# A change to a kernel

A Trainium2 kernel in raw Bass. Each change is traced through the code before it is run; then its result is given, and at the end why.

## The inputs

The reference program's inputs, by name, type and shape:

~~~text
L0_attn_x: float32 [16, 256, 128]
L0_attn_W_el: float32 [128, 24]
L0_attn_b_el: float32 [24]
L0_attn_W_le: float32 [24, 128]
L0_attn_b_le: float32 [128]
L0_ffn_router_w: float32 [64, 128]
L0_ffn_e_bias: float32 [64]
L0_ffn_Wg: float32 [64, 128, 64]
L0_ffn_Wu: float32 [64, 128, 64]
L0_ffn_Wd: float32 [64, 64, 128]
L0_ffn_SWg: float32 [128, 128]
L0_ffn_SWu: float32 [128, 128]
L0_ffn_SWd: float32 [128, 128]
~~~

## The kernel

This version passes the check below. Parts that the changes do not touch are left out, as marked.

~~~python
from contextlib import ExitStack
import concourse.bass as bass
from concourse import mybir
ALU = mybir.AluOpType
ACT = mybir.ActivationFunctionType
AX = mybir.AxisListType
F32 = mybir.dt.float32
F32R = mybir.dt.float32r
BF16 = mybir.dt.bfloat16
I32 = mybir.dt.int32
P = 128
D = 128
CODE = 24
CHECK = 12
NE = 64
NG = 8
GE = NE // NG
TOPG = 4
DI = 64
PAIR = 2
NPAIR = NE // PAIR
SCALE = 2.5
LN_EPS = 1e-5
FD_EPS = 1e-10
SCALES = (2, 4, 8, 16, 32)
BIG = 3.0e38
SIG_HALF = 2.0 ** -24
BIT = 16
C_IDENT = 0
C_DFT = 128
C_HB = 256
C_WB = 384
C_IOTA = 576
C_KA = 640
C_KA2 = 641
C_EIDX = 642
C_ONE = 643
C_LX = 644
C_NRM = 649
C_NEGT = 654
C_PAT = 655
NCONST = 656
K_FOLD = 0
K_TRI = 128
K_LEVEL_OF = 256
K_LEVEL = 310
K_LATER = 339
K_ID = 371
K_CODE = 403
K_PACK = 404
K_UP = 408
NSORT = 536
FIRST = ((0, 1), (0, 1), (0, 1), (0, 1))
SECOND = ((2, 3, 4), (2, 3, 4), (2, 3, 4), (2, 3, 4))
PA = 5
LV = NPAIR - PA + 1
X_COEF = D + 4
XW = X_COEF + NE
NS = 4
def recurrent_block_kernel(nc, x, const, sort_const, w_el, wle_pad, bel_col, router_t, e_bias, wgu, wd, shared, out):
    T = x.shape[0]
    NT = T // P
    NCH = 4
    CT = NT // NCH
    RT = NT // 2
    QT = NT // 4
    BLK = 512
    TB = BLK // P
    NB = T // BLK
    HB = NB // 2
    SEG = 2 * BLK
    ST = SEG // P
    LAG = 3
    x_rows = x.rearrange("(p j) e -> p (j e)", j=NT)
    out_rows = out.rearrange("(p j) e -> p (j e)", j=NT)
    coef_dram = nc.dram_tensor("coef_by_expert", [NE, T], F32).ap()
    rows_dram = nc.dram_tensor("rows_sorted", [T, XW], F32).ap()
    rank_dram = nc.dram_tensor("coef_by_rank_sorted", [NE + PAIR, T], F32).ap()
    moe_dram = nc.dram_tensor("moe_rows", [T, D], F32).ap()
    moe_rows = moe_dram.rearrange("(p j) e -> p (j e)", j=NT)
    with ExitStack() as ctx:
        def sb(name, shape, dt=F32):
            return ctx.enter_context(nc.sbuf_tensor(name, shape, dt))
        def sem(name):
            return ctx.enter_context(nc.semaphore(name))
        gu_ps = ctx.enter_context(nc.psum_tensor("gu_ps", [P, 4, BLK], F32))
        y_ps = ctx.enter_context(nc.psum_tensor("y_ps", [P, 4, BLK], F32))
        def shared_place(tensors):
            with ExitStack() as until:
                return [until.enter_context(nc.sbuf_tensor(n, s, dt)) for n, s, dt in tensors]
        (x_sb,) = shared_place([("x_sb", [P, NT * D], F32)])
        xs_h = [sb(f"xs_h{b}", [P, SEG], F32R) for b in range(2)]
        xs_l = [sb(f"xs_l{b}", [P, SEG], F32R) for b in range(2)]
        masked = x_sb[:, 0:RT * NE].rearrange("p (t e) -> p t e", e=NE)
        taken = x_sb[:, RT * NE:2 * RT * NE].rearrange("p (t e) -> p t e", e=NE)
        blk = x_sb[0:1, 2 * RT * NE:2 * RT * NE + SCALES[-1] ** 2]
        n_b, n_g = NE - PAIR * PA, LV + 1
        level_of = x_sb[:, 0:NT * n_b].rearrange("p (j r) -> p j r", r=n_b)
        picked = x_sb[:, 0:NT * LV].rearrange("p (j b) -> p j b", b=LV)
        reach = x_sb[:, NT * n_b:NT * (n_b + n_g)].rearrange("p (j b) -> p j b", b=n_g)
        ahead = x_sb[:, NT * (n_b + n_g):NT * (n_b + n_g + NT)].rearrange("p (j i) -> p j i", i=NT)
        cst = sb("cst", [P, NCONST])
        srt = sb("srt", [P, NSORT])
        wel_sb = sb("wel_sb", [P, CODE])
        bel_sb = sb("bel_sb", [P, 1])
        bel_t = sb("bel_t", [P, 1])
        rt_sb = sb("rt_sb", [P, NE])
        eb_sb = sb("eb_sb", [P, NE])
        bn6 = sb("bn6", [P, NT, 6])
        mv = sb("mv", [P, NT, 2])
        std = sb("std", [P, NT])
        rstd = sb("rstd", [P, NT])
        xc = sb("xc", [P, NT, XW])
        xh = sb("xh", [P, T], F32R)
        xl = sb("xl", [P, T], F32R)
        flat = xc[:, :, :].rearrange("p j e -> p (j e)")
        xr = [flat[:, b * ST * X_COEF:(b + 1) * ST * X_COEF].rearrange("p (t e) -> p t e", e=X_COEF) for b in range(2)]
        xr_coef = [flat[:, 2 * ST * X_COEF + b * ST * NE:2 * ST * X_COEF + (b + 1) * ST * NE] for b in range(2)]
        yr = flat[:, 2 * ST * XW:2 * ST * XW + SEG]
        moe_back = flat[:, 0:T]
        gt = [flat[:, T + b * BLK:T + (b + 1) * BLK] for b in range(2)]
        nmr = sb("nmr", [P, NT])
        ext = sb("ext", [P, 2, NT])
        mm2 = sb("mm2", [P, 2])
        mmr = sb("mmr", [P, 2])
        den = sb("den", [1, 2])
        sums = sb("sums", [1, 8])
        mean = sb("mean", [1, 8])
        cnt = sb("cnt", [1, 8])
        lns = sb("lns", [1, 8])
        dimc = sb("dimc", [P, 2])
        ang = sb("ang", [P, 16])
        cel = sb("cel", [P, CODE])
        hb_bf = sb("hb_bf", [P, P], BF16)
# ... lines 135 to 198 left out
        WP = 3 * D
# ... lines 200 to 297 left out
        coef_s_ready = sem("coef_s_ready")
        coef_s_out = sem("coef_s_out")
        xs_h_ready = sem("xs_h_ready")
        xs_ready = sem("xs_ready")
        ids_ready = sem("ids_ready")
        misc_full = sem("misc_full")
        raw_a_in = [sem(f"raw_a_in{b}") for b in range(2)]
        wa_h_ready = sem("wa_h_ready")
        wa_l_ready = sem("wa_l_ready")
        cb_a_in = [sem(f"cb_a_in{b}") for b in range(3)]
        raw_gu_in = [sem(f"raw_gu_in{b}") for b in range(2)]
        raw_wd_in = [sem(f"raw_wd_in{b}") for b in range(2)]
        gu_h_ready = sem("gu_h_ready")
        gu_l_ready = sem("gu_l_ready")
        wd_h_ready = sem("wd_h_ready")
        wd_l_ready = sem("wd_l_ready")
        cb_s_in = [sem(f"cb_s_in{b}") for b in range(2)]
        gu_ready = sem("gu_ready")
        silu_ready = sem("silu_ready")
        sgc_ready = sem("sgc_ready")
        h_ready = sem("h_ready")
        hh_ready = sem("hh_ready")
        hl_ready = sem("hl_ready")
        down_done = sem("down_done")
        y_free = sem("y_free")
        yr_ready = [sem(f"yr_ready{b}") for b in range(2)]
        yr_out = [sem(f"yr_out{b}") for b in range(2)]
        x_again = sem("x_again")
        moe_in = [sem(f"moe_in{s}") for s in range(NS)]
        summed = sem("summed")
        sum_ready = sem("sum_ready")
        gate_ready = sem("gate_ready")
        gs_ready = sem("gs_ready")
        res_ready = sem("res_ready")
        res_out = [sem(f"res_out{i}") for i in range(4)]
        block = ctx.enter_context(nc.Block())
        listing = y_ps[:, 3, :]
        extremes_t = y_ps[0:1, 0, 0:2 * P].rearrange("p (i n) -> p i n", i=2)
        S_BANK = (2, 3, 0, 1, 0, 1, 2, 3)
        g_bank = gu_ps[:, 0, :]
        misc = gu_ps[:, 3, :]
        def y_bank(b):
            return gu_ps[:, 1 + b, :]
        def u_bank(q):
            return y_ps[:, q, :]
        RANK_BANK = (gu_ps[:, 1, :], gu_ps[:, 2, :], gu_ps[:, 3, :], y_ps[:, 2, :])
        def tile(buf, j):
            return buf[:, j * D:(j + 1) * D]
        def xn_tile(j):
            return xc[:, j, 0:D]
        def columns(s, b):
            return slice(s * SEG + b * BLK, s * SEG + (b + 1) * BLK)
        def block_columns(k):
            return slice(k * BLK, (k + 1) * BLK)
        first_units = [(s, b, p) for s in range(NS) for p in (None, *FIRST[s]) for b in range(2)]
        second_units = [(s, b, p) for s in range(NS) for p in SECOND[s] for b in range(2)]
        N1, N2 = len(first_units), len(second_units)
        begin_1 = [first_units.index((s, 0, None)) for s in range(NS)] + [N1]
        begin_2 = [second_units.index((s, 0, SECOND[s][0])) for s in range(NS)] + [N2]
        cb_uses = [(1, s, p) for s in range(NS) for p in FIRST[s]] + [(2, s, p) for s in range(NS) for p in SECOND[s]]
        cb_use = {what: a for a, what in enumerate(cb_uses)}
        n_uses_1 = sum(len(FIRST[s]) for s in range(NS))
        def weigher(n):
            if first_units[n][2] is None:
                return None
            return "pool" if n < 4 or n >= N1 - 2 else "dve"
        def weighed(n):
            return sum(weigher(i) == "pool" for i in range(n + 1))
        BEHIND = N1 - weighed(N1 - 1)
        LAST_DVE = 8
        turns = [("coef", 0), ("x", 0, 0), ("x", 0, 1)]
        for s in range(NS):
            if s + 1 < NS:
                turns += [("coef", s + 1), ("x", s + 1, 0), ("x", s + 1, 1)]
            if s > 0:
                turns += [("y", s - 1, 0), ("y", s - 1, 1)]
        turns += [("y", NS - 1, 0), ("y", NS - 1, 1)]
        for k in range(0, NB, 2):
            turns += [("add", k), ("add", k + 1), ("back", k), ("back", k + 1)]
        turn = {what: i for i, what in enumerate(turns)}
        ADD_AT = (12, 13, 16, 17, 21, 22)
        BACK_AT = (14, 15, 19, 20)
        def segments(eng):
            packed = eng.value_load(depths[0:1, 0:1], min_val=0, max_val=32 ** NS - 1)
            doubles = [eng.snap(packed // 32 ** s % 32 // 2 + 1, min_val=1, max_val=16) for s in range(NS)]
            first = [N1]
            for s in range(NS):
                first.append(eng.snap(doubles[s] * 4 + first[s], min_val=N1 + 4, max_val=N1 + 4 * 16 * (s + 1)))
            return first, doubles
        def later_doubles(eng, first, doubles, body):
            with eng.Fori(1, 17, 4) as begin:
                with eng.If(begin < doubles):
                    with eng.Fori(begin, begin + 4) as i:
                        with eng.If(i < doubles):
                            body(eng.snap(i * 4 + first, min_val=N1 + 4, max_val=N1 + 4 * 80))
        @block.sync
        def _(sp):
            w = TB * D
            for g in range(NB):
                sp.dma_start(x_sb[:, g * w:(g + 1) * w], x_rows[:, g * w:(g + 1) * w]).then_inc(x_in[g], 16)
                if g == 5:
                    sp.dma_start(cst[:, :], const).then_inc(cst_in, 16)
                    sp.dma_start(rt_sb[:, :], router_t).then_inc(rt_in, 16)
            for dst, src in ((wel_sb, w_el), (wle_sb, wle_pad), (bel_sb, bel_col), (sraw, shared)):
                sp.dma_start(dst[:, :], src).then_inc(small_in, 16)
            sp.dma_start(eb_sb[:, :], e_bias.to_broadcast([P, NE])).then_inc(small_in, 16)
            sp.dma_start(srt[:, :], sort_const).then_inc(srt_in, 16)
            sp.wait_ge(zero_ready, 1)
            sp.dma_start(rank_dram[NE:NE + PAIR, :].rearrange("r (q n) -> (r q) n", n=NE), zeros[:, :])\
              .then_inc(zero_rows_out, 16)
            by_tile = coef_dram.rearrange("e (c t a p) -> e c t a p", c=NCH, a=2, p=P)
            for c in range(NCH):
                sp.wait_ge(coeft_ready, c + 1)
                for a in range(2):
                    sp.dma_start(by_tile[:, c, :, a, :],
                                 coef_t[a * NE:(a + 1) * NE, c, :].rearrange("e (t p) -> e t p", p=P)
                                 ).then_inc(coeft_out[c], 16)
            sp.wait_ge(order_ready, 1)
            def experts(k):
                both = sp.value_load(order[0:1, k:k + 1], min_val=0, max_val=NE * NE - 1)
                return [sp.snap(both % NE, min_val=0, max_val=NE - 1), sp.snap(both // NE, min_val=0, max_val=NE - 1)]
            def load_a_weights(i, chosen):
                to = raw_a[i % 2]
                gate_up = to[:, 0:2 * D].rearrange("p (what m i) -> p m what i", what=2, m=PAIR)
                for m, e in enumerate(chosen):
                    pick = bass.ds(e, 1)
                    sp.dma_start(gate_up[:, m], wgu[pick].rearrange("a h w i -> (a h) w i")).then_inc(raw_a_in[i % 2], 16)
                    sp.dma_start(to[m * DI:(m + 1) * DI, 2 * D:3 * D],
                                 wd[pick].rearrange("a i h -> (a i) h")).then_inc(raw_a_in[i % 2], 16)
            def load_a_coefs(a, chosen, s):
                for m, e in enumerate(chosen):
                    sp.dma_start(cb_a[a % 3][m * DI:(m + 1) * DI, :],
                                 coef_dram[bass.ds(e, 1), s * SEG:(s + 1) * SEG].to_broadcast([DI, SEG])
                                 ).then_inc(cb_a_in[a % 3], 16)
            def load_gate_up(chosen, b):
                for m, e in enumerate(chosen):
                    sp.dma_start(raw_gu[b][:, m * D:(m + 1) * D],
                                 wgu[bass.ds(e, 1)].rearrange("a h w i -> (a h) (w i)")).then_inc(raw_gu_in[b], 16)
            def load_down(chosen, b):
                for m, e in enumerate(chosen):
                    sp.dma_start(raw_wd[b][m:P:PAIR, :],
                                 wd[bass.ds(e, 1)].rearrange("a i h -> (a i) h")).then_inc(raw_wd_in[b], 16)
            def load_s_coefs(s, j):
                k = PA + j
                sp.dma_start(cb_s[j % 2],
                             rank_dram[PAIR * k:PAIR * (k + 1), s * SEG:(s + 1) * SEG].unsqueeze(0)
                             .to_broadcast([DI, PAIR, SEG])).then_inc(cb_s_in[j % 2], 16)
            def first_done(a):
                _, s, p = cb_uses[a]
                return first_units.index((s, 1, p)) + 1
            def coefs_of_use(a):
                _, s, p = cb_uses[a]
                if a >= 3:
                    sp.wait_ge(h_ready, first_done(a - 3))
                load_a_coefs(a, chosen[p], s)
            chosen = [experts(0)]
            load_a_weights(0, chosen[0])
            for c in range(NCH):
                sp.wait_ge(coeft_out[c], 32)
            coefs_of_use(0)
            chosen.append(experts(1))
            load_a_weights(1, chosen[1])
# ... lines 460 to 479 left out
            def load_segment(s):
                if s >= 2:
                    sp.wait_ge(ids_ready, s - 1)
                rows = rows_dram[s * SEG:(s + 1) * SEG].rearrange("(p t) e -> p t e", t=ST)
                sp.dma_start(xr_coef[s % 2].rearrange("p (t e) -> p t e", e=NE), rows[:, :, X_COEF:XW]
                             ).then_inc(xr_in[s % 2], 16)
                sp.dma_start(xr[s % 2], rows[:, :, 0:X_COEF]).then_inc(xr_in[s % 2], 16)
            def store_coefs(s):
                sp.wait_ge(coef_s_ready, s + 1)
                for a in range(2):
                    sp.dma_start(rank_by_tile[:, s, :, a, :],
                                 coef_s[a * NE:(a + 1) * NE, :].rearrange("r (i p) -> r i p", p=P)).then_inc(coef_s_out, 16)
# ... lines 492 to 498 left out
            def segment(s):
                n0 = first[s]
                def use(j):
                    if s > 0 or j >= 2:
                        sp.wait_ge(sgc_ready, n0 + (2 * j - BEHIND - 2))
                    load_s_coefs(s, j)
                def use_down(j, chosen):
                    if s > 0 or j >= 2:
                        sp.wait_ge(wd_l_ready, n0 + (2 * j - N1 - 2))
                    load_down(chosen, j % 2)
                def gate_up(j, chosen):
                    if s > 0 or j >= 2:
                        sp.wait_ge(gu_l_ready, n0 + (2 * j - N1 - 2))
                    load_gate_up(chosen, j % 2)
                def double(i, even):
                    if s > 0 or i > 0:
                        odd = experts(PA + 2 * i + 1)
                        gate_up(2 * i + 1, odd)
                    else:
                        odd = second
                    if i == 0:
# ... lines 520 to 525 left out
                    if 2 * i + 2 < NPAIR - PA:
# ... lines 527 to 532 left out
                        with sp.Else():
                            gate_up(2 * i + 2, begin)
                            use(2 * i + 1)
                            use_down(2 * i + 1, odd)
                    else:
                        gate_up(2 * i + 2, begin)
                        use(2 * i + 1)
                        use_down(2 * i + 1, odd)
                double(0, begin)
            for s in range(NS):
# ... lines 543 to 547 left out
                segment(s)
            end = first[NS]
            sp.wait_ge(gu_l_ready, end - N1)
            load_gate_up(second, 1)
            def later_b_coefs(p):
                _, s, i = cb_uses[n_uses_1 + p]
                done = 2 * (p - 3) + 2
                if done <= LAST_DVE:
                    sp.wait_ge(h_ready, end + done)
                else:
                    sp.wait_ge(sgc_ready, end + (done - LAST_DVE - BEHIND))
                load_a_coefs(n_uses_1 + p, chosen[i], s)
            def store(k):
                sp.wait_ge(res_ready, k + 1)
                sp.dma_start(out_rows[:, block_columns(k)], res[k % 4]).then_inc(res_out[k % 4], 16)
            later_b_coefs(3)
            sp.wait_ge(gu_ready, 2 * end)
            for k in range(NB):
                sp.dma_start(x_sb[:, block_columns(k)], x_rows[:, block_columns(k)]).then_inc(x_again, 16)
# ... lines 567 to 581 left out
        def _(pe):
            def mm3(out_ap, lhs, rhs, start=True):
                (lh, ll), (rh, rl) = lhs, rhs
                pe.matmul(out_ap, ll, rh, start=start, stop=False, skip_group_check=True)
                pe.matmul(out_ap, lh, rl, start=False, stop=False, skip_group_check=True)
                return pe.matmul(out_ap, lh, rh, start=False, stop=True, skip_group_check=True)
            pe.wait_ge(cst_in, 16)
            def transposes(g):
                pe.wait_ge(xn_dve_ready, g + 1)
                pe.wait_ge(xn_act_ready, g + 1)
                if g >= 4:
                    pe.wait_ge(xfull_ready, g - 3)
                for t in range(TB):
                    last = pe.transpose(gu_ps[:, g % 4, t * P:(t + 1) * P], xn_tile(g * TB + t), ident)
                last.then_inc(xt_ready, 1)
            def logits(g):
                pe.wait_ge(xl_ready, g + 1)
                if g == 0:
                    pe.wait_ge(rt_l_ready, 1)
                for t in range(TB):
                    j = g * TB + t
                    at = j % CT * NE
                    last = mm3(y_ps[:, j // CT, at:at + NE], (tile(xh, j), tile(xl, j)), (rt_h[:, :], rt_l[:, :]))
                last.then_inc(logit_ready, 1)
# ... lines 606 to 625 left out
            def turn_coefs(c):
                pe.wait_ge(score_ready, c + 1)
                for t in range(CT // 2):
                    j = c * CT + 2 * t
                    last = pe.transpose(y_ps[:, c, t * P:(t + 1) * P],
                                        coef[:, j:j + 2, :].rearrange("p t e -> p (t e)"), ident)
                last.then_inc(coeft_ps_ready, 1)
# ... lines 633 to 657 left out
            def count_uses():
                pe.wait_ge(coeft_ready, NCH)
                pe.wait_ge(srt_in, 16)
                for c in range(NCH):
                    last = pe.matmul(listing[:, 0:1], srt[:, K_FOLD:K_FOLD + P], uses[:, c:c + 1], start=(c == 0),
                                     stop=(c == NCH - 1))
                last.then_inc(used_ps_ready, 1)
            def spread_keys():
                pe.wait_ge(key_ready, 1)
                pe.transpose(listing[:, NE:2 * NE], ukey[0:NE, 0:1].to_broadcast([NE, P]), ident[0:NE, 0:NE])\
                  .then_inc(row_ready, 1)
            def list_experts():
                pe.wait_ge(place_ready, 1)
                pe.matmul(listing[0:1, 2 * NE:3 * NE], cst[0:NE, C_EIDX:C_EIDX + 1], place[0:NE, 0:NE],
                          start=True, stop=True).then_inc(order_ps_ready, 1)
            def rank_coefs(c):
                for t in range(CT // 2):
                    last = pe.matmul(RANK_BANK[c][:, t * P:(t + 1) * P], coef_t[:, c, t * P:(t + 1) * P], place[:, :],
                                     start=True, stop=True)
                last.then_inc(by_rank_ps_ready, 1)
            pe.wait_ge(circ_l_ready, 1)
            pe.wait_ge(wle_l_ready, 1)
            def filtered(g):
                at = slice(g * BLK, (g + 1) * BLK)
                if g == 2:
                    pe.wait_ge(pat_ready, 2)
                if 4 <= g < 6:
                    pe.wait_ge(s_ready, g - 1)
                mm3(gu_ps[:, S_BANK[g], :], (circ_h[:, :], circ_l[:, :]), (xh[:, at], xl[:, at]))
            def decoded(g):
                q, c = g // 2, g % 2
                o = gu_ps[:, S_BANK[g], :]
                if g < 2:
                    pe.wait_ge(corr_ready, c + 1)
                cc = corr[:, c * BLK:(c + 1) * BLK]
                pe.matmul(o, wle_l[:, q * D:(q + 1) * D], cc, start=False, stop=False, skip_group_check=True)
                pe.matmul(o, wle_h[:, q * D:(q + 1) * D], cc, start=False, stop=True,
                          skip_group_check=True).then_inc(s_ps_ready, 1)
# ... lines 696 to 714 left out
            def parts(h, l):
                return (h[:, 0:2 * D], l[:, 0:2 * D]), (h[:, 2 * D:3 * D], l[:, 2 * D:3 * D])
            SHARED = parts(sw_h, sw_l)
            A = [parts(wa_h[i], wa_l[i]) for i in range(3)]
            GU = [(gu_h[b], gu_l[b]) for b in range(2)]
            WD = [(wd_h[b][:, :], wd_l[b][:, :]) for b in range(2)]
            def gate_up(n, w, moving, at, q):
                if not (isinstance(n, int) and n == 0):
                    pe.wait_ge(silu_ready, n)
                (wh, wl), (mh, ml) = w, moving
                for what, to in ((0, g_bank), (1, u_bank(q))):
                    mine = slice(what * D, (what + 1) * D)
                    mm3(to, (wh[:, mine], wl[:, mine]), (mh[:, at], ml[:, at])).then_inc(gu_ready, 1)
            def down(n, w, q, b, first_of=None):
                pe.wait_ge(hl_ready, n + 1)
                if first_of and first_of > 2 * NS:
                    pe.wait_ge(summed, 2 * (first_of - 2 * NS) + b - 1)
                elif first_of:
                    pe.wait_ge(y_free, 2 * first_of + b - 1)
                mm3(y_bank(b), w, (hh[q], hl[q]), start=first_of is not None).then_inc(down_done, 1)
            def to_misc(what):
# ... lines 736 to 744 left out
                elif kind == "add":
                    pe.wait_ge(sum_ready, i + 1)
                else:
                    pe.wait_ge(res_ready, i + 1)
            def turn_segment_coefs(s):
                pe.wait_ge(xr_in[s % 2], 32 * (s // 2 + 1))
                to_misc(("coef", s))
                for i in range(TB):
                    last = pe.transpose(misc[:, i * P:(i + 1) * P],
                                        xr_coef[s % 2][:, i * 2 * NE:(i + 1) * 2 * NE], ident)
                last.then_inc(misc_full, 1)
            def turn_segment(s, b):
                to_misc(("x", s, b))
                for t in range(TB):
                    last = pe.transpose(misc[:, t * P:(t + 1) * P], xr[s % 2][:, b * TB + t, 0:D], ident)
                last.then_inc(misc_full, 1)
            def turn_sorted_sums(s, b):
                to_misc(("y", s, b))
                pe.wait_ge(y_free, 2 * (NS + s) + b + 1)
                for t in range(TB):
                    at = (b * TB + t) * P
                    last = pe.transpose(misc[:, t * P:(t + 1) * P], yb[:, at:at + P], ident)
                last.then_inc(misc_full, 1)
            def turn_moe(k):
                to_misc(("add", k))
                pe.wait_ge(moe_in[k // 2], 32)
                for t in range(TB):
                    last = pe.transpose(misc[:, t * P:(t + 1) * P], tile(moe_back, k * TB + t), ident)
                last.then_inc(misc_full, 1)
            def turn_back(k):
                to_misc(("back", k))
                pe.wait_ge(gs_ready, k + 1)
                for t in range(TB):
                    last = pe.transpose(misc[:, t * P:(t + 1) * P], gt[k % 2][:, t * P:(t + 1) * P], ident)
                last.then_inc(misc_full, 1)
            def totals():
                pe.wait_ge(reach_ready, 1)
                pe.matmul(misc[0:1, 32:32 + n_g], cst[:, C_ONE:C_ONE + 1], in_row[:, :], start=True, stop=True)
                pe.matmul(misc[:, 0:LV], srt[:, K_TRI:K_TRI + P], in_row[:, 0:LV], start=True, stop=False)
                pe.matmul(misc[:, 0:LV], srt[:, K_UP:K_UP + P], in_row[:, 1:n_g], start=False, stop=True)\
                  .then_inc(totals_ready, 1)
            whole = (xh, xl)
            def set_of(p):
                return SHARED if p is None else A[p % 3]
            pe.wait_ge(sw_l_ready, 1)
            for n, (s, b, p) in enumerate(first_units):
                if n == 2:
                    pe.wait_ge(by_rank_ready, NCH)
                elif n == 3:
                    pe.wait_ge(order_ready, 1)
                if p is not None and b == 0:
                    pe.wait_ge(wa_l_ready, p + 1)
                gate_up(n, set_of(p)[0], whole, columns(s, b), n % 4)
                if n == 2:
                    totals()
                if n >= LAG:
                    o, ob, op = first_units[n - LAG]
                    down(n - LAG, set_of(op)[1], (n - LAG) % 4, ob, o if op is None else None)
            pe.wait_ge(depth_ready, 1)
            first, doubles = segments(pe)
            turn_segment_coefs(0)
            turn_segment(0, 0)
            turn_segment(0, 1)
            def double(n, s, before, extra, begins=None):
                moving = (xs_h[s % 2], xs_l[s % 2])
                at = [slice(b * BLK, (b + 1) * BLK) for b in range(2)]
                if begins is not None:
                    pe.wait_ge(xs_ready, 2 * s + 1)
                pe.wait_ge(gu_l_ready, n - (N1 - 2))
                gate_up(n, GU[0], moving, at[0], 0)
                down(n - 3, before[0], 1, 1)
                extra(0)
                if begins is not None:
                    pe.wait_ge(xs_ready, 2 * s + 2)
                gate_up(n + 1, GU[0], moving, at[1], 1)
                if before is RING:
                    pe.wait_ge(wd_l_ready, n - N1)
                down(n - 2, before[1], 2, 0)
                extra(1)
                pe.wait_ge(gu_l_ready, n - (N1 - 4))
                gate_up(n + 2, GU[1], moving, at[0], 2)
                down(n - 1, before[2], 3, 1)
                extra(2)
                gate_up(n + 3, GU[1], moving, at[1], 3)
                pe.wait_ge(wd_l_ready, n - (N1 - 2))
                down(n, WD[0], 0, 0, begins)
                if begins is not None:
                    pe.wait_ge(y_free, 2 * begins)
                    pe.matmul(y_bank(1), zero_w[:, :], xs_h[s % 2][:, at[0]], start=True, stop=True)
                extra(3)
            RING = (WD[0], WD[1], WD[1])
            def later(n, s):
                double(n, s, RING, lambda u: None)
            def segment(s):
                def extra(u):
                    if u == 0 and s + 1 < NS:
                        turn_segment_coefs(s + 1)
                    elif u in (1, 2) and s + 1 < NS:
                        turn_segment(s + 1, u - 1)
                    elif u == 3 and s > 0:
                        turn_sorted_sums(s - 1, 0)
                last_of_first = tuple(set_of(p)[1] for _, _, p in first_units[-LAG:])
                double(first[s], s, RING if s > 0 else last_of_first, extra, NS + s)
                later_doubles(pe, first[s], doubles[s], lambda n: later(n, s))
                if s > 0:
                    turn_sorted_sums(s - 1, 1)
            for s in range(NS):
                segment(s)
            end = first[NS]
            for u, (s, b, p) in enumerate(second_units):
                if b == 0:
                    pe.wait_ge(wa_l_ready, p + 1)
                gate_up(end + u, set_of(p)[0], whole, columns(s, b), u % 4)
                if u < LAG:
                    if u == 1:
                        pe.wait_ge(wd_l_ready, end - N1)
                    down(end + (u - LAG), RING[u], u + 1, (u + 1) % 2)
                else:
                    o, ob, op = second_units[u - LAG]
                    down(end + (u - LAG), set_of(op)[1], (u - LAG) % 4, ob, 2 * NS + o if op == SECOND[o][0] else None)
                if u in (3, 4):
                    turn_sorted_sums(NS - 1, u - 3)
                elif u in ADD_AT:
                    turn_moe(ADD_AT.index(u))
                elif u in BACK_AT:
                    turn_back(BACK_AT.index(u))
            for i in range(LAG):
                u = N2 - LAG + i
                down(end + u, set_of(second_units[u][2])[1], u % 4, u % 2)
                if len(BACK_AT) + i < len(ADD_AT):
                    turn_back(len(BACK_AT) + i)
            for k in range(len(ADD_AT), NB, 2):
                turn_moe(k)
                turn_moe(k + 1)
                turn_back(k)
                turn_back(k + 1)
        @block.scalar
        def _(act):
            steps = [0]
            def then(ins):
                steps[0] += 1
                ins.then_inc(act_step, 1)
                act.wait_ge(act_step, steps[0])
            def deviation(r):
                act.wait_ge(var_ready, r + 1)
                act.activation(std[:, r * RT:(r + 1) * RT], mv[:, r * RT:(r + 1) * RT, 1], ACT.Sqrt)\
                   .then_inc(std_ready, 1)
            def normalise(r):
                act.wait_ge(rstd_ready, r + 1)
                for g in range(r * HB, (r + 1) * HB):
                    for j in (g * TB + 2, g * TB + 3):
                        last = act.activation(xn_tile(j), tile(x_sb, j), ACT.Identity, bias=nmr[:, j:j + 1],
                                              scale=rstd[:, j:j + 1])
                    last.then_inc(xn_act_ready, 1)
            def high_x(g):
                act.wait_ge(xt_ready, g + 1)
                at = slice(g * BLK, (g + 1) * BLK)
                act.activation(xh[:, at], gu_ps[:, g % 4, :], ACT.Copy).then_inc(xh_ready, 1)
                act.activation(s_t[:, at], gu_ps[:, g % 4, :], ACT.Copy).then_inc(xfull_ready, 1)
            def sigmoids(c):
                act.wait_ge(logit_ready, 2 * c + 2)
                act.activation(score[:, c * CT:(c + 1) * CT, :].rearrange("p t e -> p (t e)"), y_ps[:, c, :],
                               ACT.Sigmoid).then_inc(score_ready, 1)
            deviation(0)
            normalise(0)
            act.wait_ge(rt_in, 16)
            act.activation(rt_h[:, :], rt_sb[:, :], ACT.Copy).then_inc(rt_h_ready, 1)
            high_x(0)
            high_x(1)
            deviation(1)
            high_x(2)
            high_x(3)
            normalise(1)
            for c in range(2):
                sigmoids(c)
            for g in range(4, NB):
                high_x(g)
            act.wait_ge(blk_ready, 1)
            for i, sc in enumerate(SCALES):
                last = act.activation(beside[i], blk[0:1, 0:sc * sc], ACT.Copy,
                                      accum_out=sums[0:1, i:i + 1])
            last.then_inc(sums_ready, 1)
            act.wait_ge(cnt_ready, 1)
            act.activation(lns[0:1, 0:5], cnt[0:1, 0:5], ACT.Ln).then_inc(ln_ready, 1)
            for c in range(2, NCH):
                sigmoids(c)
            act.wait_ge(small_in, 80)
            act.activation(wle_h[:, :], wle_sb[:, :], ACT.Copy).then_inc(wle_h_ready, 1)
            act.activation(sw_h[:, :], sraw[:, :], ACT.Copy).then_inc(sw_h_ready, 1)
            act.wait_ge(dim_ps_ready, 1)
            act.activation(dimc[:, 0:1], gu_ps[:, 3, 0:1], ACT.Copy).then_inc(dimc_ready, 1)
            act.wait_ge(ang_ready, 1)
            act.activation(ang[:, 6:8], ang[:, 4:6], ACT.Sin).then_inc(sin_ready, 1)
            act.activation(warm[:, :], cst[:, C_ONE:C_ONE + 1], ACT.Silu)
            act.wait_ge(circ_ps_ready, 1)
            act.activation(circ[:, :], gu_ps[:, 3, 128:256], ACT.Copy).then_inc(circ_ready, 1)
            act.wait_ge(circ_ready, 1)
            act.activation(circ_h[:, :], circ[:, :], ACT.Copy).then_inc(circ_h_ready, 1)
            act.wait_ge(cel_ps_ready, 1)
            act.wait_ge(zero_ready, 1)
            act.activation(cel[:, :], gu_ps[:, 3, 256:256 + CODE], ACT.Copy).then_inc(cel_ready, 1)
            for q in range(4):
                last = act.activation(cel_h[:, q, 32 * q:32 * q + CODE], gu_ps[:, 3, 256:256 + CODE], ACT.Copy)
            last.then_inc(cel_h_ready, 1)
            def copy_coefs(c):
                act.wait_ge(coeft_ps_ready, c + 1)
                act.activation(coef_t[:, c, :], y_ps[:, c, :], ACT.Copy, accum_out=uses[:, c:c + 1])\
                   .then_inc(coeft_ready, 1)
            act.wait_ge(bel_ready, 1)
# ... lines 954 to 981 left out
            def split_a(i, to):
                act.wait_ge(raw_a_in[i % 2], 64 * (i // 2 + 1))
                act.activation(wa_h[to][:, :], raw_a[i % 2][:, :], ACT.Copy).then_inc(wa_h_ready, 1)
            def split_gate_up(n, b):
                act.wait_ge(raw_gu_in[b], n * 8 - (8 * (N1 + 2 * b) - 64))
                act.wait_ge(gu_ready, n * 2 + 4)
                act.activation(gu_h[b][:, :].rearrange("p (w i m) -> p w i m", w=2, m=PAIR),
                               raw_gu[b][:, :].rearrange("p (m w i) -> p w i m", w=2, m=PAIR), ACT.Copy)\
                   .then_inc(gu_h_ready, 2)
            def split_down(n, b):
                act.wait_ge(raw_wd_in[b], n * 8 - (8 * (N1 + 2 * b) - 32))
                act.wait_ge(down_done, n - 2)
                act.activation(wd_h[b][:, :], raw_wd[b][:, :], ACT.Copy).then_inc(wd_h_ready, 2)
            def silu(n, b):
                act.wait_ge(gu_ready, n * 2 + 1)
                act.activation(sg[b], g_bank, ACT.Silu).then_inc(silu_ready, 1)
            def high(n, q):
                if not isinstance(n, int) or n >= 4:
                    act.wait_ge(down_done, n - 3)
                act.wait_ge(h_ready, n + 1)
                act.activation(hh[q], u_bank(q), ACT.Copy).then_inc(hh_ready, 1)
            def keep_sums(s, b, n):
                act.wait_ge(down_done, n + 1)
                if s > NS and b == 0:
                    act.wait_ge(misc_full, turn[("y", s - NS - 1, 1)] + 1)
                to = y_a[:, columns(s, b)] if s < NS else yb[:, b * BLK:(b + 1) * BLK]
                act.activation(to, y_bank(b), ACT.Copy).then_inc(y_free, 1)
            def copy_segment_coefs(s):
                act.wait_ge(misc_full, turn[("coef", s)] + 1)
                if s > 0:
                    act.wait_ge(coef_s_out, 32 * s)
                act.activation(coef_s[:, :], misc, ACT.Copy).then_inc(coef_s_ready, 1)
            def high_segment(s, b):
                act.wait_ge(misc_full, turn[("x", s, b)] + 1)
                act.activation(xs_h[s % 2][:, b * BLK:(b + 1) * BLK], misc, ACT.Copy).then_inc(xs_h_ready, 1)
            for n in range(N1):
                s, b, p = first_units[n]
                m = n - begin_1[s]
                if n >= 2:
                    if weigher(n - 2) == "pool":
                        act.wait_ge(sgc_ready, weighed(n - 2))
                    else:
                        act.wait_ge(h_ready, n - 1)
                silu(n, b)
# ... lines 1026 to 1072 left out
            def segment(s):
                def extra(u):
                    if s + 1 < NS:
                        if u == 0:
                            copy_segment_coefs(s + 1)
                        else:
                            high_segment(s + 1, u - 1)
                double(first[s], extra, lambda b: keep_sums(NS + s - 1, b, first[s] + (b - 2)))
# ... lines 1081 to 1085 left out
            for s in range(NS):
                segment(s)
            end = first[NS]
            def turned_sums(b):
                act.wait_ge(misc_full, turn[("y", NS - 1, b)] + 1)
                act.wait_ge(yr_out[b], 64 * (NS - 1))
                act.activation(yr[:, b * BLK:(b + 1) * BLK], misc, ACT.Copy).then_inc(yr_ready[b], 1)
            def activate(k):
                act.wait_ge(sum_ready, k + 1)
                act.activation(gt[k % 2], gt[k % 2], ACT.Silu).then_inc(gate_ready, 1)
            for u in range(N2):
                if u < 2:
                    act.wait_ge(sgc_ready, end + (u - BEHIND - 1))
                elif u - 2 < LAST_DVE:
                    act.wait_ge(h_ready, end + (u - 1))
                else:
                    act.wait_ge(sgc_ready, end + (u - 1 - LAST_DVE - BEHIND))
                silu(end + u, u % 2)
                if u in (2, 3):
                    keep_sums(2 * NS - 1, u - 2, end + (u - 4))
                high(end + (u - 1), (u - 1) % 4)
                if u in (3, 4):
                    turned_sums(u - 3)
                if u - 1 in ADD_AT:
                    activate(ADD_AT.index(u - 1))
            high(end + (N2 - 1), (N2 - 1) % 4)
            for k in range(len(ADD_AT), NB):
                activate(k)
        @block.vector
        def _(dve):
            steps = [0]
            def then(ins):
                steps[0] += 1
                ins.then_inc(dve_step, 1)
                dve.wait_ge(dve_step, steps[0])
            def stats(r):
                for g in range(r * HB, (r + 1) * HB):
                    dve.wait_ge(x_in[g], 16)
                    for j in range(g * TB, (g + 1) * TB):
                        last = dve.bn_stats(bn6[:, j, :], tile(x_sb, j))
                return last
            def variance(r):
                for j in range(r * RT, (r + 1) * RT):
                    last = dve.bn_aggr(mv[:, j, :], bn6[:, j, :])
                then(last)
                cs = slice(r * RT, (r + 1) * RT)
                dve.tensor_scalar(mv[:, cs, 1], mv[:, cs, 1], LN_EPS, None, ALU.add).then_inc(var_ready, 1)
            def extremes(c):
                v = x_sb[:, c * CT * D:(c + 1) * CT * D].rearrange("p (t d) -> p t d", d=D)
                dve.tensor_reduce(ext[:, 0, c * CT:(c + 1) * CT], v, AX.X, ALU.max)
                return dve.tensor_reduce(ext[:, 1, c * CT:(c + 1) * CT], v, AX.X, ALU.min)
# ... lines 1137 to 1170 left out
            def spread():
                dve.wait_ge(mm_turned, 1)
                then(dve.tensor_reduce(mmr[0:1, :], extremes_t, AX.X, ALU.max))
                then(dve.tensor_scalar(den[0:1, 0:1], mmr[0:1, 0:1], mmr[0:1, 1:2], FD_EPS, ALU.add, ALU.add))
                dve.reciprocal(den[0:1, 1:2], den[0:1, 0:1]).then_inc(den_ready, 1)
            def counts():
                dve.wait_ge(sums_ready, 1)
                then(dve.tensor_tensor(mean[0:1, 0:5], sums[0:1, 0:5], cst[0:1, C_NRM:C_NRM + 5], ALU.mult))
                for i, sc in enumerate(SCALES):
                    last = dve.tensor_scalar(beside[i], blk[0:1, 0:sc * sc], mean[0:1, i:i + 1], None,
                                             ALU.is_gt, ALU.add, accum_out=cnt[0:1, i:i + 1])
                then(last)
                dve.tensor_scalar(cnt[0:1, 0:5], cnt[0:1, 0:5], 1.0, None, ALU.max).then_inc(cnt_ready, 1)
            dve.wait_ge(zero_ready, 1)
            for r in range(2):
# ... lines 1186 to 1228 left out
                if r == 0:
                    last.then_inc(winv_ready, 1)
                else:
                    then(last)
                    for c in range(2):
# ... lines 1234 to 1254 left out
            def times_up(n, b, q, by):
                dve.wait_ge(gu_ready, n * 2 + 2)
                dve.tensor_tensor(u_bank(q), u_bank(q), by, ALU.mult).then_inc(h_ready, 1)
            def weigh_here(n, b, cb):
                dve.wait_ge(silu_ready, n + 1)
                then(dve.tensor_tensor(sgc[b], sg[b], cb[:, b * BLK:(b + 1) * BLK], ALU.mult))
            def low(n, q):
                dve.wait_ge(hh_ready, n + 1)
                dve.tensor_tensor(hl[q], u_bank(q), hh[q].bitcast(F32), ALU.subtract).then_inc(hl_ready, 1)
            def first_pass(n):
# ... lines 1265 to 1268 left out
                elif by == "pool":
                    dve.wait_ge(sgc_ready, weighed(n))
                else:
                    a = cb_use[1, s, p]
                    if b == 0:
                        dve.wait_ge(cb_a_in[a % 3], 32 * (a // 3 + 1))
                    weigh_here(n, b, cb_a[a % 3])
                times_up(n, b, n % 4, sg[b] if by is None else sgc[b])
                if n >= 1:
                    low(n - 1, (n - 1) % 4)
            def level_row(at, n):
                return srt[:, at:at + n].unsqueeze(1).to_broadcast([P, NT, n])
# ... lines 1281 to 1313 left out
            def low_gate_up(n, b):
                dve.wait_ge(gu_h_ready, n - (N1 - 6))
                dve.tensor_tensor(gu_l[b][:, :].rearrange("p (w i m) -> p w i m", w=2, m=PAIR),
                                  raw_gu[b][:, :].rearrange("p (m w i) -> p w i m", w=2, m=PAIR),
                                  gu_h[b][:, :].rearrange("p (w i m) -> p w i m", w=2, m=PAIR).bitcast(F32), ALU.subtract)\
                   .then_inc(gu_l_ready, 2)
            def low_down(n, b):
                dve.wait_ge(wd_h_ready, n - (N1 - 2))
                dve.tensor_tensor(wd_l[b][:, :], raw_wd[b][:, :], wd_h[b][:, :].bitcast(F32), ALU.subtract)\
                   .then_inc(wd_l_ready, 2)
            def low_segment(s, b):
                dve.wait_ge(xs_h_ready, 2 * s + b + 1)
                at = slice(b * BLK, (b + 1) * BLK)
                dve.tensor_tensor(xs_l[s % 2][:, at], misc, xs_h[s % 2][:, at].bitcast(F32), ALU.subtract)\
                   .then_inc(xs_ready, 1)
                if b == 1:
                    dve.tensor_copy(ids[:, s * ST:(s + 1) * ST], xr[s % 2][:, :, D]).then_inc(ids_ready, 1)
            def turned_sums(s, b):
                dve.wait_ge(misc_full, turn[("y", s, b)] + 1)
                if s > 0:
                    dve.wait_ge(yr_out[b], 64 * s)
                dve.tensor_copy(yr[:, b * BLK:(b + 1) * BLK], misc).then_inc(yr_ready[b], 1)
# ... lines 1336 to 1342 left out
            def double(n, extra):
                for u in range(4):
                    dve.wait_ge(sgc_ready, n + (u + 1 - BEHIND))
                    times_up(n + u, u % 2, u, sgc[u % 2])
                    low(n + (u - 1), (u - 1) % 4)
                    if u % 2 == 0:
                        low_down(n + u, u // 2)
                    else:
                        low_gate_up(n + (u - 1), u // 2)
                    extra(u)
            def low_a(i, to):
                dve.wait_ge(wa_h_ready, i + 1)
                dve.tensor_tensor(wa_l[to][:, :], raw_a[i % 2][:, :], wa_h[to][:, :].bitcast(F32), ALU.subtract)\
                   .then_inc(wa_l_ready, 1)
            def segment(s):
                def extra(u):
                    if u in (1, 2) and s + 1 < NS:
                        low_segment(s + 1, u - 1)
                    elif u == 3 and s > 0:
                        turned_sums(s - 1, 0)
# ... lines 1363 to 1369 left out
            for s in range(NS):
                segment(s)
            end = first[NS]
            def add_sums(s, b):
                at = columns(s, b)
                dve.wait_ge(down_done, end + (begin_2[s + 1] - 1 + b))
                dve.tensor_tensor(y_a[:, at], y_bank(b), y_a[:, at], ALU.add).then_inc(summed, 1)
            def add_moe(k):
                dve.wait_ge(misc_full, turn[("add", k)] + 1)
                dve.wait_ge(summed, k + 1)
                dve.tensor_tensor(gt[k % 2], misc, y_a[:, block_columns(k)], ALU.add).then_inc(sum_ready, 1)
            def add_input(k):
                dve.wait_ge(misc_full, turn[("back", k)] + 1)
                if k >= 4:
                    dve.wait_ge(res_out[k % 4], 16)
                dve.tensor_tensor(res[k % 4], misc, x_sb[:, block_columns(k)], ALU.add).then_inc(res_ready, 1)
            for u in range(N2):
                s, b, p = second_units[u]
                m = u - begin_2[s]
                if u < LAST_DVE:
                    a = n_uses_1 + u // 2
                    if u % 2 == 0:
                        dve.wait_ge(cb_a_in[a % 3], 32 * (a // 3 + 1))
                    weigh_here(end + u, u % 2, cb_a[a % 3])
                else:
                    dve.wait_ge(sgc_ready, end + (u + 1 - LAST_DVE - BEHIND))
                times_up(end + u, u % 2, u % 4, sgc[u % 2])
                low(end + (u - 1), (u - 1) % 4)
                if s > 0 and m in (1, 2):
                    add_sums(s - 1, m - 1)
                if u in ADD_AT:
                    add_moe(ADD_AT.index(u))
                elif u in BACK_AT:
                    if u == BACK_AT[0]:
                        dve.wait_ge(x_again, 16 * NB)
                    add_input(BACK_AT.index(u))
            low(end + (N2 - 1), (N2 - 1) % 4)
            if len(BACK_AT) < len(ADD_AT):
                add_input(len(BACK_AT))
            add_sums(NS - 1, 0)
            if len(BACK_AT) < len(ADD_AT):
                add_input(len(BACK_AT) + 1)
            add_sums(NS - 1, 1)
            for k in range(len(ADD_AT), NB, 2):
                add_moe(k)
                add_moe(k + 1)
# ... lines 1416 to 1418 left out
        def _(pool):
            steps = [0]
            def then(ins):
                steps[0] += 1
                ins.then_inc(pool_step, 1)
                pool.wait_ge(pool_step, steps[0])
# ... lines 1425 to 1434 left out
            def low_x(g):
                at = slice(g * BLK, (g + 1) * BLK)
                pool.wait_ge(xh_ready, g + 1)
                pool.wait_ge(xfull_ready, g + 1)
                pool.tensor_tensor(xl[:, at], s_t[:, at], xh[:, at].bitcast(F32), ALU.subtract)\
                    .then_inc(xl_ready, 1)
# ... lines 1441 to 1447 left out
            def bias_scores(r):
                pool.wait_ge(score_ready, 2 * (r + 1))
                at = slice(r * RT, (r + 1) * RT)
                pool.tensor_tensor(sfc[:, at, :], score[:, at, :], eb_sb[:, :].unsqueeze(1).to_broadcast([P, RT, NE]),
                                   ALU.add).then_inc(sfc_ready, 1)
# ... lines 1453 to 1504 left out
            def low_a(i, to):
                pool.wait_ge(wa_h_ready, i + 1)
                pool.tensor_tensor(wa_l[to][:, :], raw_a[i % 2][:, :], wa_h[to][:, :].bitcast(F32), ALU.subtract)\
                    .then_inc(wa_l_ready, 1)
            def weigh(n, b, cb):
                if not isinstance(n, int) or n >= 2:
                    pool.wait_ge(h_ready, n - 1)
                pool.wait_ge(silu_ready, n + 1)
                pool.tensor_tensor(sgc[b], sg[b], cb[:, b * BLK:(b + 1) * BLK], ALU.mult).then_inc(sgc_ready, 1)
            pool.wait_ge(srt_in, 16)
            then(pool.tensor_copy(xc[:, :, D:X_COEF], srt[:, K_ID:K_ID + NT].unsqueeze(2).to_broadcast([P, NT, X_COEF - D])))
            def first_pass(n):
                s, b, p = first_units[n]
                a = cb_use[1, s, p]
                if b == 0:
                    pool.wait_ge(cb_a_in[a % 3], 32 * (a // 3 + 1))
                weigh(n, b, cb_a[a % 3])
# ... lines 1522 to 1534 left out
            def scatter(s, t):
                b = t // TB
                if t % TB == 0:
                    pool.wait_ge(yr_ready[b], s + 1)
                col = s * ST + t
                pool.indirect_dma_start(moe_dram, bass.IndirectOffsetOnAxis(ids[:, col:col + 1], 0), tile(yr, t), None)\
                    .then_inc(yr_out[b], 16)
            def double(n, extra):
                for u in range(4):
                    if u % 2 == 0:
                        pool.wait_ge(cb_s_in[u // 2], n * 4 - (4 * N1 - 16))
                    weigh(n + u, u % 2, cb_s[u // 2])
                    extra(u)
            for s in range(NS):
                def spread(u):
                    if s >= 2:
                        scatter(s - 2, 2 * u)
                        scatter(s - 2, 2 * u + 1)
                double(first[s], spread)
                later_doubles(pool, first[s], doubles[s], lambda n: double(n, lambda u: None))
            end = first[NS]
            for u in range(LAST_DVE):
                s = NS - 2 + u // 4
                scatter(s, u % 4 * 2)
                scatter(s, u % 4 * 2 + 1)
            def scale_code(k):
                pool.wait_ge(gate_ready, k + 1)
                pool.tensor_tensor(gt[k % 2], gt[k % 2], s_t[:, block_columns(k)], ALU.mult).then_inc(gs_ready, 1)
            for u in range(LAST_DVE, N2):
                a = n_uses_1 + u // 2
                if u % 2 == 0:
                    pool.wait_ge(cb_a_in[a % 3], 32 * (a // 3 + 1))
                weigh(end + u, u % 2, cb_a[a % 3])
                if u - 1 in ADD_AT:
                    scale_code(ADD_AT.index(u - 1))
            for k in range(len(ADD_AT), NB):
                scale_code(k)
def _constants():
# ... lines 1573 to 1617 left out
def kernel(L0_attn_x, L0_attn_W_el, L0_attn_b_el, L0_attn_W_le, L0_attn_b_le, L0_ffn_router_w, L0_ffn_e_bias,
# ... lines 1619 to 1644 left out
    args = {n: nc.dram_tensor(f"in_{n}", a.shape, mybir.dt.from_np(a.dtype), kind="ExternalInput").ap()
            for n, a in arrays.items()}
    out = nc.dram_tensor("out_y", arrays["x"].shape, F32, kind="ExternalOutput").ap()
# ... lines 1648 to 1651 left out
~~~

## The check

Each version is built for the chip and then run in the instruction-level simulator with its race detector on. The run must end, and the outputs must be finite and agree with the reference within bounds. A version can fail by a data race, a semaphore race, a deadlock, NaN or inf, wrong values, a read of memory that it has not written, or a refusal by the build. The simulator fills memory that was never written with NaN and refuses most reads of bytes that still belong to an earlier tile. The race detector takes semaphore waits and drains, with what follows from them, as order. Queue order serves between TensorE's matmuls and transposes, except in the row-tile case below; on another engine it does not order a compute instruction's write after an earlier compute instruction's read, whatever the distance. It also counts as data races, when nothing orders them, two engines on one PSUM bank and 32-partition quadrant, reads included; two matmuls from different row tiles of one tiling mode into one bank and quadrant; and two Pool instructions in which different Q7 cores both read or both write the same 16 partitions, the cores being counted from each operand's start partition. A wait on an engine's compute instruction covers its earlier compute instructions. Most reads of SBUF or PSUM bytes last written under another tensor's name are refused, padding included.

## Change 1, to the kernel above

~~~diff
--- before.py
+++ after.py
@@ -50,8 +50,8 @@
 K_PACK = 404
 K_UP = 408
 NSORT = 536
-FIRST = ((0, 1), (0, 1), (0, 1), (0, 1))
-SECOND = ((2, 3, 4), (2, 3, 4), (2, 3, 4), (2, 3, 4))
+FIRST = ((0, 1), (0, 1), (0, 1, 2), (0, 1, 2))
+SECOND = ((2, 3, 4), (2, 3, 4), (3, 4), (3, 4))
 PA = 5
 LV = NPAIR - PA + 1
 X_COEF = D + 4
@@ -375,8 +375,8 @@
         for k in range(0, NB, 2):
             turns += [("add", k), ("add", k + 1), ("back", k), ("back", k + 1)]
         turn = {what: i for i, what in enumerate(turns)}
-        ADD_AT = (12, 13, 16, 17, 21, 22)
-        BACK_AT = (14, 15, 19, 20)
+        ADD_AT = (12, 13, 17, 18)
+        BACK_AT = (15, 16)
         def segments(eng):
             packed = eng.value_load(depths[0:1, 0:1], min_val=0, max_val=32 ** NS - 1)
             doubles = [eng.snap(packed // 32 ** s % 32 // 2 + 1, min_val=1, max_val=16) for s in range(NS)]
@@ -870,7 +870,8 @@
                     turn_back(BACK_AT.index(u))
             for i in range(LAG):
                 u = N2 - LAG + i
-                down(end + u, set_of(second_units[u][2])[1], u % 4, u % 2)
+                o, ob, op = second_units[u]
+                down(end + u, set_of(op)[1], u % 4, ob, 2 * NS + o if u < begin_2[o] + 2 else None)
                 if len(BACK_AT) + i < len(ADD_AT):
                     turn_back(len(BACK_AT) + i)
             for k in range(len(ADD_AT), NB, 2):
~~~

### Trace

1. The diff, hunk by hunk.
- `FIRST`/`SECOND`: pair 2 moves from the second pass to the first for segments 2 and 3. This touches the unit lists, `wa_h[2]`/`wa_l[2]`, the `cb_a` rotation, and every count made from N1, N2, `begin_1`, `begin_2`, `n_uses_1`.
- `ADD_AT`/`BACK_AT`: the final turns through `misc` move, touching `gt`, `res`, `sum_ready`, `gs_ready`, `res_ready`.
- TensorE tail: `down` receives a `first_of`, touching `y_bank(b)` and `summed`.

2. Coverage and counts. Segments 0 and 1 run pairs 0,1 then 2,3,4; segments 2 and 3 run 0,1,2 then 3,4. Each pair meets each segment once. `first_units` has 6+6+8+8 = 28, `begin_1` = 0,6,12,20,28. `second_units` has 6+6+4+4 = 20, `begin_2` = 0,6,12,16,20. `n_uses_1` = 10. T is 4096, so NB = 8.

3. Does N1 = 28 upset the fixed banks of `double`, which uses u banks 0 to 3? 28 % 4 = 0, and each double adds 4, so `end % 4` is 0 too. `weigher` gives pool units 2, 3, 26, 27; BEHIND = 24. At n = 28 the first double waits `sgc_ready` 28+1-24 = 5, one above the four of the first pass. Closed.

4. Handoff to the doubles. `first_units[-LAG:]` are 25 (pair 1), 26 and 27 (pair 2): A[1], A[2], A[2]. `down(n - 3, before[0], 1, 1)` is unit 25, 25 % 4 = 1, b = 1. Units 26 and 27 take q 2, 3 and b 0, 1. All match.

5. Who fills A[2] in time? TensorE now executes `pe.wait_ge(wa_l_ready, p + 1)` with 3 before unit 18. Set 2 has its own buffers, and `raw_a[0]` frees after set 0 is split. The calls of `split_a(2, ...)`, `low_a(2, ...)` and `load_a_weights(2, ...)` are left out. A call placed after unit 18's dependents would deadlock; no printed line shows that.

6. `cb_a`: `coefs_of_use` waits `first_done(a - 3)`, computed from the lists. Use 9 is (3, pair 2); its last unit is 27, weighed by Pool, whose `first_pass` waits `cb_a_in[0]` at 32*4 = 128, the fourth use of slot 0 (0,3,6,9). In the second pass a = 10 + u//2; u = 0 waits slot 1 at 32*4, uses 1,4,7,10. Closed; the loops issuing some of these loads are left out.

7. Second-pass sums. `add_sums(0, ·)` runs at u = 7, 8; `(1, ·)` at 13, 14; `(2, ·)` at 17, 18. For s = 2, b = 0 the wait is end+15, met by down of unit 14 at TensorE u = 17. Unit 16 is issued at u = 19 with `summed >= 5`, given by DVE u = 17.

8. Unit 17, b = 1, now falls in the tail. Would it accumulate onto segment 2? `u < begin_2[o] + 2` is 17 < 18, so `first_of` = 11, the matmul starts a group and waits `summed >= 6`, from DVE u = 18. Units 18 and 19 get None and accumulate. The old tail would have been wrong here; this hunk closes it.

9. Turn order. TensorE: add0 at 12, add1 at 13, back0 at 15, back1 at 16, add2 at 17, add3 at 18, then back2, back3 in the tail, then add4 onward. This equals `turns`. i = 2 fails `4 < 4`, so no extra turn.

10. Can these stall? back0 at u = 15 needs `gs_ready` 1: Pool u = 13, after ACT u = 13, after DVE u = 12; none needs TensorE past 13. add2 at 17 needs `res_ready` 2 from DVE u = 16, whose back1 was turned at 16. add3 at 18 needs `sum_ready` 3 from DVE u = 17. back3 needs `gs_ready` 4: Pool and ACT u = 19, DVE u = 18. In the DVE tail `add_sums(NS - 1, 0)` needs unit 18 down, issued before back3; `add_input(3)` follows it. The cycle does not close.

11. `gt` reuse: add2 overwrites `gt[0]` at DVE u = 17 after `add_input(0)` waited `misc_full` for back0, so the transposes have read it. add4 follows `add_input(2)` likewise. `summed` for add3 is 4, reached at u = 14. `res` still has four slots and waits `res_out` from k = 4.

12. Bank reuse: `gate_up(n)` rewrites u bank n % 4 after `down(n - 4)` waited `hl_ready`, so DVE has finished reading. The y banks are held by `summed`. No bank pair is left unordered.

13. Weighing: the printed counts all follow the lists, and the short last segment is handled. The riskiest new access is unit 18's use of A[2], closed on TensorE by `pe.wait_ge(wa_l_ready, p + 1)`; the residual risk is a left-out producer placed too late, a deadlock. The forecast is a pass.

Verdict before the run: it passes the check (chance of passing: 70 in 100).

### Result

The version passed the check. It also gave the right result on a Trainium2 chip.

## Why change 1 passed

A near version failed with a data race:

~~~text
PsumBankConflict: PSUM bank conflict (core 0): PE WRITE(gu_ps) and the earlier DVE READ(gu_ps) both use PSUM bank 2, partitions 0-31, and nothing orders them: the earlier instruction is DVE instruction #597 and engine PE is only synchronized with DVE instructions through #596.
Prior Instruction I-10881 : DVE TensorTensor wait:S[down_done]>=R[DVE_tmp_10837] out=[dt.float32@y_a_set+2560:[[4096, 128], [1, 512]]] in=[dt.float32@gu_ps_set+1024:[[2048, 128], [1, 512]], dt.float32@y_a_set+2560:[[4096, 128], [1, 512]]] op=AluOpType.add  update:S[summed]++1
[cut]
~~~

From that version to this one:

~~~diff
--- before.py
+++ after.py
@@ -871,5 +871,6 @@
             for i in range(LAG):
                 u = N2 - LAG + i
-                down(end + u, set_of(second_units[u][2])[1], u % 4, u % 2)
+                o, ob, op = second_units[u]
+                down(end + u, set_of(op)[1], u % 4, ob, 2 * NS + o if u < begin_2[o] + 2 else None)
                 if len(BACK_AT) + i < len(ADD_AT):
                     turn_back(len(BACK_AT) + i)
~~~

The risky place is unit 17, the first unit of segment 3 with b = 1. With `begin_2` = 0, 6, 12, 16, 20 and LAG = 3, its `down` now falls in the TensorE tail, on `y_bank(1)`, PSUM bank 2 of `gu_ps`. `add_sums(2, 1)` reads that bank at DVE u = 18.

The near version called `down` without `first_of`, so it waited only `hl_ready`. Its message shows the DVE read at `gu_ps_set+1024` (bank 2) into `y_a_set+2560` (2*1024 + 512), which is `add_sums(2, 1)`, instruction #597. TensorE was ordered only through #596, likely `low(17)`, which stands just before it. The message does not name the write; unit 17's down is likely.

The new line passes `2 * NS + o if u < begin_2[o] + 2 else None`: 17 < 18 gives 11, so `down` waits `summed` at 2*3 + 1 - 1 = 6, the increment of #597, and starts a new group. Without `start`, segment 2's sums would also have stayed in the total; not run past the conflict.

The deciding rule, two engines on one bank and quadrant, stands in both the message and the Trainium skill's PSUM page. The passing kernel had `begin_2[3]` = 18 and N2 = 24, so units 18 and 19 were started in the main loop and the tail held none.

The trace in hindsight. The forecast was right. Step 8 decided it: unit 17, `first_of` = 11, `summed >= 6` from DVE u = 18. It named the accumulation; the bank conflict that the near version met first is closed by the same wait. Step 12 is false in "The y banks are held by `summed`": segment 0's second-pass starts have `first_of` = 8 and wait `y_free` at 15 + b. Step 13 ranked unit 18's use of A[2] as riskiest; the near run points to unit 17's down. Step 5 rested on left-out `split_a` and `low_a` calls, and step 6 partly on left-out loads. The pass settles in the simulator that neither deadlocked. The other printed counts recompute.

To carry over. When per-segment work lists are shortened in a software-pipelined matmul loop, check whether the first unit of an accumulation group has slid into the drain tail, and whether the tail still passes the group start and the wait for the bank's last reader.
